# A change to a kernel

A Trainium2 kernel in raw Bass. Each change is traced through the code before it is run; then its result is given, and at the end why.

## The inputs

From the reference program:

~~~python
kernel_name = 'mk_xattn_ffn_d1_seqx_r8_9f8753'
~~~

The reference program's inputs, by name, type and shape:

~~~text
x: float32 [8, 256, 128]
ctx_512: float32 [8, 1601, 64]
L0_xattn_Wq: float32 [128, 128]
L0_xattn_bq: float32 [128]
L0_xattn_Wk: float32 [64, 128]
L0_xattn_bk: float32 [128]
L0_xattn_Wv: float32 [64, 128]
L0_xattn_bv: float32 [128]
L0_ffn_norm_weight: float32 [128]
L0_ffn_router_w: float32 [8, 128]
L0_ffn_sw1: float32 [128, 512]
L0_ffn_sb1: float32 [512]
L0_ffn_sw2: float32 [512, 128]
L0_ffn_sb2: float32 [128]
L0_ffn_ew1: float32 [8, 128, 512]
L0_ffn_eb1: float32 [8, 512]
L0_ffn_ew2: float32 [8, 512, 128]
L0_ffn_eb2: float32 [8, 128]
~~~

## The kernel

This version passes the check below. Parts that the changes do not touch are left out, as marked.

~~~python
from contextlib import ExitStack
import concourse.bass as bass
from concourse import mybir
F32 = mybir.dt.float32
F32R = mybir.dt.float32r
ALU = mybir.AluOpType
ACT = mybir.ActivationFunctionType
AX = mybir.AxisListType.X
P = 128
def wait(eng, sem, value):
    if not (isinstance(value, int) and value <= 0):
        eng.wait_ge(sem, value)
class Chain:
    def __init__(self, eng, sem):
        self.eng, self.sem, self.base, self.n = eng, sem, 0, 0
    def step(self, ins):
        ins.then_inc(self.sem, 1)
        self.n += 1
        self.eng.wait_ge(self.sem, self.base + self.n)
    def enter(self, i, per_round):
        self.first, self.per_round = self.n, per_round
        self.base = (i - 1) * per_round
    def leave(self, rounds):
        assert self.n == self.first + self.per_round, (self.n - self.first, self.per_round)
        self.base, self.n = 0, self.first + rounds * self.per_round
def xattn_moe_kernel(nc, x, ctx, Wq, bq, Wk, bk, Wv, bv, nw, router_w, sw1, sb1, sw2, sb2,
                     ew1, eb1, ew2, eb2, out):
    B, LQ, D = x.shape
    NK, KD = ctx.shape[1:]
    E, _, H = ew1.shape
    T = B * LQ
    NT = T // P
    HB = H // P
    KT = NK // P
    TAIL = NK - KT * P
    TAILE = TAIL + TAIL % 2
    NKT = KT + 1
    NE = E + 1
    CH = 512
    NC = T // CH
    BLK = NE * HB
    PAIRS = B // 2
    assert D == P and LQ == 2 * P and 2 * KD == P and T % CH == 0 and B % 2 == 0
    GROUPS = [(a, min(a + 4, NKT)) for a in range(0, NKT, 4)]
    NG = len(GROUPS)
    def tile_rows(j):
        return P if j < KT else TAIL
    xt = x.rearrange("b (s p) d -> p (b s) d", p=P)
    ot = out.rearrange("b (s p) d -> p (b s) d", p=P)
    comb_d = nc.dram_tensor("comb_scratch", (E, T), F32, kind="Internal").ap()
    with ExitStack() as st:
        def sb(name, shape, dt=F32, ctx_=None):
            return (ctx_ or st).enter_context(nc.sbuf_tensor(name, shape, dt))
        def sem(name):
            return st.enter_context(nc.semaphore(name))
        xa = sb("xa", [P, NT, D])
        xTh = sb("xTh", [P, T], F32R)
        xTl = sb("xTl", [P, T], F32R)
# ... lines 59 to 64 left out
        lgT = sb("lgT", [E, T])
        combT = sb("combT", [E, T])
        rwTh = sb("rwTh", [P, E], F32R)
        rwTl = sb("rwTl", [P, E], F32R)
        ph1 = ExitStack()
        craw = [sb(f"craw{u}", [P, NKT, KD], F32, ph1) for u in range(2)]
        cnat = [sb(f"cnat{u}", [P, NKT, 2 * KD], F32R, ph1) for u in range(2)]
        cT = [sb(f"cT{u}", [P, KT * P + TAILE], F32R, ph1) for u in range(2)]
# ... lines 73 to 76 left out
        xn = sb("xn", [P, 2, D], F32, ph1)
        yn = sb("yn", [P, 2, D], F32, ph1)
        xnT = sb("xnT", [P, LQ], F32, ph1)
        qh = sb("qh", [P, LQ], F32R, ph1)
        ql = sb("ql", [P, LQ], F32R, ph1)
        oT = sb("oT", [P, LQ], F32, ph1)
        st6 = [sb(f"st6{i}", [P, 2, 6], F32, ph1) for i in range(2)]
        mv1 = [sb(f"mv1{u}", [P, 2, 2], F32, ph1) for u in range(2)]
        mv2 = sb("mv2", [P, 2, 2], F32, ph1)
        lnt = sb("lnt", [P, 8, 2], F32, ph1)
        mhalf = sb("mhalf", [P, 2], F32, ph1)
        eps1 = sb("eps1", [P, 2], F32, ph1)
        eps2 = sb("eps2", [P, 2], F32, ph1)
        mx = sb("mx", [P, 4], F32, ph1)
        nbias = [sb(f"nbias{s}", [P, 1], F32, ph1) for s in range(2)]
# ... lines 92 to 104 left out
        bqk = sb("bqk", [P, 2], F32, ph1)
# ... lines 106 to 123 left out
        ps = st.enter_context(nc.psum_tensor("ps", [P, 8, 512], F32))
        S = ps[:, 0:4, :].rearrange("p a b -> p (a b)")
        PT = [ps[:, 4, :], ps[:, 5, :]]
        PV = ps[:, 6, 0:LQ]
        MI = ps[:, 7, :]
        x_in0, x_in1, setup_in = sem("x_in0"), sem("x_in1"), sem("setup_in")
        ctx_in = [sem("ctx_in0"), sem("ctx_in1")]
        w_in = [sem("w_in0"), sem("w_in1")]
        consts = sem("consts")
# ... lines 133 to 135 left out
        c_split = sem("c_split")
        w_split = sem("w_split")
        pool_chain, dve_chain = sem("pool_chain"), sem("dve_chain")
        stats1, stats2 = sem("stats1"), sem("stats2")
        ln1, ln2 = sem("ln1"), sem("ln2")
        cT_full, cT_out = sem("cT_full"), sem("cT_out")
        xnT_full, xnT_out = sem("xnT_full"), sem("xnT_out")
        q_full, qh_out, q_out = sem("q_full"), sem("qh_out"), sem("q_out")
        s_done = sem("s_done")
        bias_done = sem("bias_done")
        exp_done = sem("exp_done")
        pt_full, pth_out, ptl_out = sem("pt_full"), sem("pth_out"), sem("ptl_out")
        pv_done, oT_out = sem("pv_done"), sem("oT_out")
        o_done, x1_out = sem("o_done"), sem("x1_out")
        yT_full, yTh_out, yT_out = sem("yT_full"), sem("yTh_out"), sem("yT_out")
        lg_full = sem("lg_full")
        lgT_full, lgT_out = sem("lgT_full"), sem("lgT_out")
# ... lines 153 to 163 left out
            def load_ctx(b, u):
                nc.sync.dma_start(craw[u][:, 0:KT, :], ctx[b, 0:KT * P, :].rearrange("(p j) d -> p j d", j=KT)).then_inc(ctx_in[u], 16)
                nc.sync.dma_start(craw[u][0:TAIL, KT, :], ctx[b, KT * P:NK, :]).then_inc(ctx_in[u], 16)
            def load_weights(w1, w2, u):
                nc.sync.dma_start(wraw[u][:, 0:H], w1).then_inc(w_in[u], 16)
                nc.sync.dma_start(wraw[u][:, H:2 * H].rearrange("p (j o) -> p j o", j=HB),
                                  w2.rearrange("(j p) o -> p j o", p=P)).then_inc(w_in[u], 16)
# ... lines 171 to 215 left out
        def _(pool):
# ... lines 217 to 226 left out
            def split_ctx(b, k):
                pool.wait_ge(c_hi, b + 1)
                gp.tensor_tensor(cnat[k][:, :, KD:2 * KD], craw[k][:], cnat[k][:, :, 0:KD].bitcast(F32),
                                 ALU.subtract).then_inc(c_split, 1)
            def split_weights(n, e, u):
                pool.wait_ge(w_hi, n + 1)
                gp.tensor_tensor(Wl[:, e, :], wraw[u][:], Wh[:, e, :].bitcast(F32), ALU.subtract).then_inc(w_split, 1)
            def norm1(b, k, first=False):
                pool.wait_ge(stats1, b + 1)
                if not first:
                    pool.wait_ge(xnT_full, b)
                gp.tensor_tensor(lnt[:, 0, :], mv1[k][:, :, 1], eps1[:], ALU.add)
                ch.step(gp.tensor_tensor(xn[:], xa[:, bass.ts(b, 2), :],
                                         mv1[k][:, :, 0].unsqueeze(2).broadcast_to([P, 2, D]), ALU.subtract))
                ch.step(gp.tensor_tensor(lnt[:, 1, :], lnt[:, 0, :], mhalf[:], ALU.pow))
                gp.tensor_tensor(xn[:], xn[:], lnt[:, 1, :].unsqueeze(2).broadcast_to([P, 2, D]),
                                 ALU.mult).then_inc(ln1, 1)
                gp.tensor_tensor(xa[:, bass.ts(b, 2), :], xa[:, bass.ts(b, 2), :],
                                 bvB[:].unsqueeze(1).broadcast_to([P, 2, D]), ALU.add).then_inc(xb_out, 1)
            def norm2(b, k):
                pool.wait_ge(stats2, b + 1)
                if not (isinstance(b, int) and b == 0):
                    pool.wait_ge(yT_full, b)
                gp.tensor_tensor(lnt[:, 2, :], mv2[:, :, 1], eps1[:], ALU.add)
                ch.step(gp.tensor_tensor(yn[:], xa[:, bass.ts(b, 2), :],
                                         mv2[:, :, 0].unsqueeze(2).broadcast_to([P, 2, D]), ALU.subtract))
                ch.step(gp.tensor_tensor(lnt[:, 3, :], lnt[:, 2, :], mhalf[:], ALU.pow))
                ch.step(gp.tensor_tensor(lnt[:, 4, :], mv2[:, :, 1], lnt[:, 3, :], ALU.mult))
                ch.step(gp.tensor_tensor(lnt[:, 5, :], lnt[:, 4, :], lnt[:, 3, :], ALU.mult))
                ch.step(gp.tensor_tensor(lnt[:, 6, :], lnt[:, 5, :], eps2[:], ALU.add))
                ch.step(gp.tensor_tensor(lnt[:, 7, :], lnt[:, 6, :], mhalf[:], ALU.pow))
                ch.step(gp.tensor_tensor(lnt[:, 0, :], lnt[:, 7, :], lnt[:, 3, :], ALU.mult))
                gp.tensor_tensor(yn[:], yn[:], lnt[:, 0, :].unsqueeze(2).broadcast_to([P, 2, D]),
                                 ALU.mult).then_inc(ln2, 1)
            split_ctx(0, 0)
            pool.wait_ge(setup_in, 16 * 13)
            norm1(0, 0, first=True)
            def cycle(b, k, last=False):
                if not last:
                    split_ctx(b + 1, 1 - k)
                    norm1(b + 1, 1 - k)
                first = isinstance(b, int) and b == 0
                if not first:
                    norm2(b - 1, 1 - k)
                split_weights(b, E if first else b - 1, k)
            cycle(0, 0)
            cycle(1, 1)
            with pool.Fori(1, PAIRS - 1) as i:
                ch.enter(i, 2 * (2 + 7))
                cycle(2 * i, 0)
                cycle(2 * i + 1, 1)
            ch.leave(PAIRS - 2)
            cycle(B - 2, 0)
            cycle(B - 1, 1, last=True)
            split_weights(B, B - 1, 0)
            norm2(B - 1, 1)
            pool.wait_ge(yT_full, B)
            ch.step(gp.memset(lowi[:], 1.0))
            gp.affine_select(out=lowi[:], in_=lowi[:], compare_op=ALU.is_gt, fill=0.0, base=0,
# ... lines 286 to 296 left out
        def _(act):
            a = nc.scalar
            act.wait_ge(setT, 4)
            a.copy(wqT[:], ps[:, 0, 0:D]).then_inc(setT_out, 1)
            a.copy(cols[:], ps[:, 2, 0:BLK + 4]).then_inc(setT_out, 1)
            a.copy(rwT[:], ps[:, 3, 0:E]).then_inc(setT_out, 1)
            act.wait_ge(setM, 3)
            a.copy(wqk[:], ps[:, 0, 0:2 * KD + 1]).then_inc(setM_out, 1)
            def ctx_groups(b, k):
                for g, (j0, j1) in enumerate(GROUPS):
                    act.wait_ge(cT_full, NG * b + g + 1)
                    w = (j1 - j0) * P if j1 <= KT else TAILE
                    a.copy(cT[k][:, j0 * P:j0 * P + w], PT[g % 2][:, 0:w]).then_inc(cT_out, 1)
            def queries(b):
                act.wait_ge(xnT_full, b + 1)
                a.copy(xnT[:], MI[:, 0:LQ]).then_inc(xnT_out, 1)
                act.wait_ge(q_full, b + 1)
                a.activation(qh[:], MI[:, 0:LQ], ACT.Identity, bias=bqk[:, 0:1]).then_inc(qh_out, 1)
            def ctx_hi(b, k):
                wait(act, ctx_in[k], (b + (2 - k)) * 16)
                wait(act, pv_done, b - 1)
                a.copy(cnat[k][:, :, 0:KD], craw[k][:]).then_inc(c_hi, 1)
            def weights_hi(n, e, u):
                wait(act, w_in[u], (n + (2 - u)) * 16)
                a.copy(Wh[:, e, :], wraw[u][:]).then_inc(w_hi, 1)
            def exps(g, k, s):
                act.wait_ge(bias_done, g + 1)
                a.activation(probs[s][:, 0:1024], S[:, 0:1024], ACT.Exp, bias=nbias[s][:],
                             accum_out=rsum[k][:, s, 0:1]).then_inc(exp_done, 1)
                a.activation(probs[s][:, 1024:NK], S[:, 1024:NK], ACT.Exp, bias=nbias[s][:],
                             accum_out=rsum[k][:, s, 1:2]).then_inc(exp_done, 1)
            def prob_groups(g, s, ns):
                for n in ns:
                    j0, j1 = GROUPS[n]
                    act.wait_ge(pt_full, NG * g + n + 1)
                    r = tile_rows(j1 - 1)
                    a.copy(pTh[0:r, j0:j1, s * P:(s + 1) * P],
                           PT[n % 2][0:r, 0:(j1 - j0) * P].rearrange("p (a b) -> p a b", b=P)).then_inc(pth_out, 1)
            def attn_out(b):
                act.wait_ge(pv_done, b + 1)
                a.copy(oT[:], PV).then_inc(oT_out, 1)
            def normedT(b):
                act.wait_ge(yT_full, b + 1)
                a.activation(xTh[:, bass.ts(b, LQ)], MI[:, 0:LQ], ACT.Copy, scale=cols[:, NW:NW + 1]).then_inc(yTh_out, 1)
            ctx_hi(0, 0)
            ctx_groups(0, 0)
            act.wait_ge(bqk_out, 1)
            queries(0)
            exps(0, 0, 0)
            def cycle(b, k, last=False):
                first = isinstance(b, int) and b == 0
                if not last:
                    ctx_hi(b + 1, 1 - k)
                prob_groups(2 * b, 0, (0, 1))
                exps(2 * b + 1, k, 1)
                prob_groups(2 * b, 0, (2, 3))
                if not last:
                    ctx_groups(b + 1, 1 - k)
                    queries(b + 1)
                prob_groups(2 * b + 1, 1, (0, 1))
                if not last:
                    exps(2 * b + 2, 1 - k, 0)
                prob_groups(2 * b + 1, 1, (2, 3))
                weights_hi(b, E if first else b - 1, k)
                attn_out(b)
                if not first:
                    normedT(b - 1)
            cycle(0, 0)
            cycle(1, 1)
            with act.Fori(1, PAIRS - 1) as i:
                cycle(2 * i, 0)
                cycle(2 * i + 1, 1)
            cycle(B - 2, 0)
            cycle(B - 1, 1, last=True)
            weights_hi(B, B - 1, 0)
            normedT(B - 1)
            act.wait_ge(lg_full, 1)
            a.activation(pr[:].rearrange("p t e -> p (t e)"), MI[:, 0:NT * E], ACT.Exp, scale=-1.0).then_inc(nexp, 1)
            act.wait_ge(combT_full, 1)
            a.copy(combT[:], S[0:E, 0:T]).then_inc(combT_out, 1)
            def relus(c):
                for m in range(BLK):
                    j = m % HB
                    act.wait_ge(up_done, BLK * c + m + 1)
                    wait(act, split_out, BLK * c + m - 1)
                    a.activation(rl[m % 2][:], ps[:, j, :], ACT.Relu, bias=cols[:, B1 + m:B1 + m + 1]).then_inc(relu_out, 1)
# ... lines 383 to 386 left out
        def _(pe):
# ... lines 388 to 396 left out
            mm(ps[:, 1, 0:1], wk2T[:, 0:2 * KD], cols[:, BQ:BQ + 1], start=True, stop=True).then_inc(setM, 1)
            mm(ps[:, 2, 0:1], bqrep[:], cols[:, BK:BK + 1], start=True, stop=True).then_inc(setM, 1)
            def ctx_groups(b, k):
                pe.wait_ge(c_split, b + 1)
                for g, (j0, j1) in enumerate(GROUPS):
                    if g < 2:
                        wait(pe, ptl_out, NG * (2 * b - 1) - 1 + g)
                    else:
                        pe.wait_ge(cT_out, NG * b + g - 1)
                    for j in range(j0, j1):
                        r = P if j < KT else TAILE
                        last = tr(PT[g % 2][:, (j - j0) * P:(j - j0) * P + r],
                                  cnat[k][0:r, j, :].bitcast(F32), ident[0:r, 0:r])
                    last.then_inc(cT_full, 1)
            def queries(b):
                pe.wait_ge(ln1, b + 1)
                wait(pe, x1_out, b - 1)
                for s in range(2):
                    last = tr(MI[:, s * P:(s + 1) * P], xn[:, s, :], ident[:])
                last.then_inc(xnT_full, 1)
                pe.wait_ge(xnT_out, b + 1)
                mm(MI[:, 0:LQ], wqk[:, 0:2 * KD], xnT[:], start=True, stop=True)
                for s in range(2):
                    last = mm(MI[:, LQ + s:LQ + s + 1], xnT[:, s * P:(s + 1) * P], wqk[:, 2 * KD:2 * KD + 1],
                              start=True, stop=True)
                last.then_inc(q_full, 1)
            def scores(g, b, k, s):
                if s == 0:
                    pe.wait_ge(cT_out, NG * (b + 1))
                    pe.wait_ge(q_out, b + 1)
                for half in range(2):
                    wait(pe, exp_done, 2 * g - 1 + half)
                    for a0 in range(1024 * half, min(1024 * half + 1024, KT * P + TAILE), 512):
                        w = min(512, KT * P + TAILE - a0)
                        mm(S[:, a0:a0 + w], qh[:, s * P:(s + 1) * P], cT[k][:, a0:a0 + w], start=True, stop=False)
                        last = mm(S[:, a0:a0 + w], ql[:, s * P:(s + 1) * P], cT[k][:, a0:a0 + w], start=False, stop=True)
                    last.then_inc(s_done, 1)
            def turns(g, s, ns, after_ctx=False):
                if ns[0] == 0:
                    pe.wait_ge(exp_done, 2 * g + 2)
                for n in ns:
                    j0, j1 = GROUPS[n]
                    if not (after_ctx and n < 2):
                        pe.wait_ge(ptl_out, NG * g + n - 1)
                    for j in range(j0, j1):
                        r = tile_rows(j)
                        last = tr(PT[n % 2][0:r, (j - j0) * P:(j - j0 + 1) * P],
                                  probs[s][:, j * P:j * P + r], ident[:])
                    last.then_inc(pt_full, 1)
            def attend(b, k):
                wait(pe, oT_out, b)
                for n, (j0, j1) in enumerate(GROUPS):
                    pe.wait_ge(ptl_out, NG * (2 * b + 1) + n + 1)
                    for j in range(j0, j1):
                        r = tile_rows(j)
                        mm(PV, cnat[k][0:r, j, :], pTh[0:r, j, :], start=(j == 0), stop=False)
                        last = mm(PV, cnat[k][0:r, j, :], pTl[0:r, j, :], start=False, stop=(j == NKT - 1))
                last.then_inc(pv_done, 1)
            def project(b):
                pe.wait_ge(oT_out, b + 1)
                wait(pe, lgT_out, b)
                for s in range(2):
                    last = mm(MI[:, s * P:(s + 1) * P], oT[:, s * P:(s + 1) * P], wv2[:], start=True, stop=True)
                last.then_inc(o_done, 1)
            def normedT(b):
                pe.wait_ge(ln2, b + 1)
                pe.wait_ge(x1_out, b + 1)
                for s in range(2):
                    last = tr(MI[:, s * P:(s + 1) * P], yn[:, s, :], ident[:])
                last.then_inc(yT_full, 1)
            def router(b):
                pe.wait_ge(yT_out, b + 1)
                t = bass.ts(b, LQ)
                mm(MI[0:E, 0:LQ], rwTh[:], xTh[:, t], start=True, stop=False)
                mm(MI[0:E, 0:LQ], rwTh[:], xTl[:, t], start=False, stop=False)
                mm(MI[0:E, 0:LQ], rwTl[:], xTh[:, t], start=False, stop=True).then_inc(lgT_full, 1)
            ctx_groups(0, 0)
            pe.wait_ge(setM_out, 1)
            pe.wait_ge(bqk_out, 1)
            queries(0)
            scores(0, 0, 0, 0)
            def cycle(b, k, last=False):
                first = isinstance(b, int) and b == 0
                scores(2 * b + 1, b, k, 1)
                turns(2 * b, 0, (0, 1), after_ctx=first)
                if not (isinstance(b, int) and b < 2):
                    router(b - 2)
                turns(2 * b, 0, (2, 3))
                if not first:
                    project(b - 1)
                if not last:
                    ctx_groups(b + 1, 1 - k)
                    queries(b + 1)
                    scores(2 * b + 2, b + 1, 1 - k, 0)
                turns(2 * b + 1, 1, (0, 1), after_ctx=not last)
                turns(2 * b + 1, 1, (2, 3))
                attend(b, k)
                if not first:
                    normedT(b - 1)
            cycle(0, 0)
            cycle(1, 1)
            with pe.Fori(1, PAIRS - 1) as i:
                cycle(2 * i, 0)
                cycle(2 * i + 1, 1)
            cycle(B - 2, 0)
            cycle(B - 1, 1, last=True)
            router(B - 2)
            project(B - 1)
            normedT(B - 1)
            router(B - 1)
            pe.wait_ge(lgT_out, B)
            for t in range(NT):
                last = tr(MI[:, t * E:(t + 1) * E], lgT[:, t * P:(t + 1) * P], ident[0:E, 0:E])
            last.then_inc(lg_full, 1)
# ... lines 511 to 515 left out
            LAG = 3
# ... lines 517 to 546 left out
            def out_transposes(c):
                pe.wait_ge(fin_out, c + 1)
                wait(pe, outs_out, c)
                for t in range(CH // P):
                    last = tr(MI[:, t * P:(t + 1) * P], fin[:, t * P:(t + 1) * P], ident[:])
                last.then_inc(finT_full, 1)
# ... lines 553 to 570 left out
        def _(dve):
            v = nc.vector
            ch = Chain(dve, dve_chain)
            def stats(b, of):
                for s in range(2):
                    last = v.bn_stats(st6[of][:, s, :], xa[:, 2 * b + s, :])
                return last
            def moments(dst, of, done):
                for s in range(2):
                    last = v.bn_aggr(dst[:, s, :], st6[of][:, s, :])
                last.then_inc(done, 1)
            dve.wait_ge(x_in0, 16)
            for b in range(2):
                ch.step(stats(b, 0))
                moments(mv1[b], 0, stats1)
                dve.wait_ge(stats1, b + 1)
            dve.wait_ge(setT, 4)
            v.tensor_copy(wk2T[:, 0:KD], ps[:, 1, 0:KD])
            v.tensor_copy(wk2T[:, KD:2 * KD], ps[:, 1, 0:KD]).then_inc(setT_out, 1)
            dve.wait_ge(setT_out, 4)
            v.tensor_copy(wk2T[:, 2 * KD:2 * KD + 1], cols[:, BK:BK + 1]).then_inc(setT_out, 1)
# ... lines 592 to 595 left out
            v.tensor_copy(bqk[:, 0:1], ps[:, 1, 0:1])
            v.tensor_copy(bqk[:, 1:2], ps[:, 2, 0:1]).then_inc(bqk_out, 1)
            dve.wait_ge(bqk_out, 1)
            def queries(b, k):
                dve.wait_ge(qh_out, b + 1)
                v.scalar_tensor_tensor(out=ql[:], in0=MI[:, 0:LQ], scalar=bqk[:, 0:1], in1=qh[:].bitcast(F32),
                                       op0=ALU.add, op1=ALU.subtract)
                v.tensor_scalar(cq[k][:], MI[:, LQ:LQ + 2], bqk[:, 1:2], None, ALU.add).then_inc(q_out, 1)
            def row_max(g, k, s):
                dve.wait_ge(s_done, 2 * g + 1)
                v.tensor_reduce(mx[:, 0:1], S[:, 0:1024], AX, ALU.max)
                dve.wait_ge(s_done, 2 * g + 2)
                ch.step(v.tensor_reduce(mx[:, 1:2], S[:, 1024:NK], AX, ALU.max))
                ch.step(v.scalar_tensor_tensor(out=mx[:, 2:3], in0=mx[:, 0:1], scalar=mx[:, 1:2],
                                               in1=cq[k][:, s:s + 1], op0=ALU.max, op1=ALU.add))
                v.scalar_tensor_tensor(out=nbias[s][:], in0=mx[:, 2:3], scalar=-1.0, in1=cq[k][:, s:s + 1],
                                       op0=ALU.mult, op1=ALU.add).then_inc(bias_done, 1)
            def prob_groups(g, s, ns):
                for n in ns:
                    j0, j1 = GROUPS[n]
                    dve.wait_ge(pth_out, NG * g + n + 1)
                    r = tile_rows(j1 - 1)
                    part = (slice(0, r), slice(j0, j1), slice(s * P, (s + 1) * P))
                    v.tensor_tensor(pTl[part], PT[n % 2][0:r, 0:(j1 - j0) * P].rearrange("p (a b) -> p a b", b=P),
                                    pTh[part].bitcast(F32), ALU.subtract).then_inc(ptl_out, 1)
            def row_sums(b, k):
                dve.wait_ge(exp_done, 4 * b + 4)
                ch.step(v.tensor_tensor(rinv[:, 0, :], rsum[k][:, :, 0], rsum[k][:, :, 1], ALU.add))
                v.reciprocal(rinv[:, 1, :], rinv[:, 0, :]).then_inc(rinv_out, 1)
            def x1(b):
                dve.wait_ge(rinv_out, b + 1)
                dve.wait_ge(xb_out, b + 1)
                dve.wait_ge(o_done, b + 1)
                for s in range(2):
                    last = v.scalar_tensor_tensor(out=xa[:, 2 * b + s, :], in0=MI[:, s * P:(s + 1) * P],
                                                  scalar=rinv[:, 1, s:s + 1], in1=xa[:, 2 * b + s, :],
                                                  op0=ALU.mult, op1=ALU.add)
                last.then_inc(x1_out, 1)
                dve.wait_ge(x1_out, b + 1)
            def normedT(b):
                dve.wait_ge(yTh_out, b + 1)
                t = bass.ts(b, LQ)
                v.scalar_tensor_tensor(out=xTl[:, t], in0=MI[:, 0:LQ], scalar=cols[:, NW:NW + 1],
                                       in1=xTh[:, t].bitcast(F32), op0=ALU.mult, op1=ALU.subtract).then_inc(yT_out, 1)
            def router(b):
                dve.wait_ge(lgT_full, b + 1)
                v.tensor_copy(lgT[:, bass.ts(b, LQ)], MI[0:E, 0:LQ]).then_inc(lgT_out, 1)
            dve.wait_ge(x_in1, 16)
            queries(0, 0)
            row_max(0, 0, 0)
            def cycle(b, k, last=False):
                first = isinstance(b, int) and b == 0
                ahead = not last and not (isinstance(b, int) and b == B - 2)
                row_max(2 * b + 1, k, 1)
                prob_groups(2 * b, 0, (0, 1))
                if not (isinstance(b, int) and b < 2):
                    router(b - 2)
                prob_groups(2 * b, 0, (2, 3))
                if not first:
                    x1(b - 1)
                if not last:
                    queries(b + 1, 1 - k)
                if not first:
                    stats(b - 1, 1)
                if not last:
                    if not first:
                        wait(dve, ln2, b - 1)
                    row_max(2 * b + 2, 1 - k, 0)
                    if not first:
                        moments(mv2, 1, stats2)
                if ahead:
                    stats(b + 2, 0)
                prob_groups(2 * b + 1, 1, (0, 1))
                prob_groups(2 * b + 1, 1, (2, 3))
                row_sums(b, k)
                if last:
                    dve.wait_ge(ln2, b - 1)
                    moments(mv2, 1, stats2)
                if ahead:
                    moments(mv1[k], 0, stats1)
                if not first:
                    normedT(b - 1)
            cycle(0, 0)
            cycle(1, 1)
            with dve.Fori(1, PAIRS - 1) as i:
                ch.enter(i, 2 * (4 + 1))
                cycle(2 * i, 0)
                cycle(2 * i + 1, 1)
            ch.leave(PAIRS - 2)
            cycle(B - 2, 0)
            cycle(B - 1, 1, last=True)
            router(B - 2)
            x1(B - 1)
            ch.step(stats(B - 1, 1))
            dve.wait_ge(ln2, B - 1)
            moments(mv2, 1, stats2)
            normedT(B - 1)
            router(B - 1)
            dve.wait_ge(nexp, 1)
            ch.step(v.tensor_scalar(pr[:], pr[:], 1.0, None, ALU.add))
            ch.step(v.reciprocal(pr[:], pr[:]))
# ... lines 697 to 725 left out
            def finish(c):
                dve.wait_ge(down_done, BLK * (c + 1))
                dve.wait_ge(acc_out, (E - 1) * (c + 1))
                wait(dve, finT_full, c)
                v.scalar_tensor_tensor(out=fin[:], in0=ps[:, 4 + E % 3, :], scalar=cols[:, SB2:SB2 + 1], in1=acc[:],
                                       op0=ALU.add, op1=ALU.add).then_inc(fin_out, 1)
            def store(c):
                dve.wait_ge(finT_full, c + 1)
                wait(dve, out_st, 16 * c)
                v.tensor_tensor(outs[:], MI[:].rearrange("p (t d) -> p t d", d=D),
                                xa[:, bass.ts(c, CH // P), :], ALU.add).then_inc(outs_out, 1)
# ... lines 737 to 753 left out
_INS = ['x', 'ctx_512', 'L0_xattn_Wq', 'L0_xattn_bq', 'L0_xattn_Wk', 'L0_xattn_bk', 'L0_xattn_Wv', 'L0_xattn_bv',
        'L0_ffn_norm_weight', 'L0_ffn_router_w', 'L0_ffn_sw1', 'L0_ffn_sb1', 'L0_ffn_sw2', 'L0_ffn_sb2',
        'L0_ffn_ew1', 'L0_ffn_eb1', 'L0_ffn_ew2', 'L0_ffn_eb2']
_OUTS = [((8, 256, 128), 'float32')]
def kernel(**inputs):
# ... lines 759 to 764 left out
    for name in _INS:
        a = _np.ascontiguousarray(inputs[name])
        arrays[f"in_{name}_dram"] = a
        args.append(nc.dram_tensor(f"in_{name}_dram", a.shape, _mybir.dt.from_np(a.dtype), kind="ExternalInput").ap())
    for i, (shape, dtype) in enumerate(_OUTS):
        dt = _mybir.dt.from_np(_np.dtype(dtype))
        args.append(nc.dram_tensor(f"out_{i}_dram", shape, dt, kind="ExternalOutput").ap())
# ... lines 772 to 776 left out
~~~

## The check

Each version is built for the chip and then run in the instruction-level simulator with its race detector on. The run must end, and the outputs must be finite and agree with the reference within bounds. A version can fail by a data race, a semaphore race, a deadlock, NaN or inf, wrong values, a read of memory that it has not written, or a refusal by the build. The simulator fills memory that was never written with NaN and refuses most reads of bytes that still belong to an earlier tile.

## Change 1, to the kernel above

~~~diff
--- before.py
+++ after.py
@@ -77,15 +77,17 @@
         xn = sb("xn", [P, 2, D], F32, ph1)
         yn = sb("yn", [P, 2, D], F32, ph1)
         xnT = sb("xnT", [P, LQ], F32, ph1)
-        qh = sb("qh", [P, LQ], F32R, ph1)
-        ql = sb("ql", [P, LQ], F32R, ph1)
+        qh = [sb(f"qh{u}", [P, LQ], F32R, ph1) for u in range(2)]
+        ql = [sb(f"ql{u}", [P, LQ], F32R, ph1) for u in range(2)]
         oT = sb("oT", [P, LQ], F32, ph1)
-        st6 = [sb(f"st6{i}", [P, 2, 6], F32, ph1) for i in range(2)]
-        mv1 = [sb(f"mv1{u}", [P, 2, 2], F32, ph1) for u in range(2)]
+        st6 = sb("st6", [P, NT, 6], F32, ph1)
+        st6b = sb("st6b", [P, 2, 6], F32, ph1)
+        mv1 = sb("mv1", [P, NT, 2], F32, ph1)
+        rstd1 = sb("rstd1", [P, 2, NT], F32, ph1)
         mv2 = sb("mv2", [P, 2, 2], F32, ph1)
         lnt = sb("lnt", [P, 8, 2], F32, ph1)
-        mhalf = sb("mhalf", [P, 2], F32, ph1)
-        eps1 = sb("eps1", [P, 2], F32, ph1)
+        mhalf = sb("mhalf", [P, NT], F32, ph1)
+        eps1 = sb("eps1", [P, NT], F32, ph1)
         eps2 = sb("eps2", [P, 2], F32, ph1)
         mx = sb("mx", [P, 4], F32, ph1)
         nbias = [sb(f"nbias{s}", [P, 1], F32, ph1) for s in range(2)]
@@ -126,6 +128,7 @@
         PT = [ps[:, 4, :], ps[:, 5, :]]
         PV = ps[:, 6, 0:LQ]
         MI = ps[:, 7, :]
+        CT = [ps[:, 6, :], ps[:, 7, :]]
         x_in0, x_in1, setup_in = sem("x_in0"), sem("x_in1"), sem("setup_in")
         ctx_in = [sem("ctx_in0"), sem("ctx_in1")]
         w_in = [sem("w_in0"), sem("w_in1")]
@@ -136,7 +139,7 @@
         c_split = sem("c_split")
         w_split = sem("w_split")
         pool_chain, dve_chain = sem("pool_chain"), sem("dve_chain")
-        stats1, stats2 = sem("stats1"), sem("stats2")
+        stats1, stats2_out = sem("stats1"), sem("stats2_out")
         ln1, ln2 = sem("ln1"), sem("ln2")
         cT_full, cT_out = sem("cT_full"), sem("cT_out")
         xnT_full, xnT_out = sem("xnT_full"), sem("xnT_out")
@@ -231,55 +234,55 @@
             def split_weights(n, e, u):
                 pool.wait_ge(w_hi, n + 1)
                 gp.tensor_tensor(Wl[:, e, :], wraw[u][:], Wh[:, e, :].bitcast(F32), ALU.subtract).then_inc(w_split, 1)
-            def norm1(b, k, first=False):
-                pool.wait_ge(stats1, b + 1)
-                if not first:
-                    pool.wait_ge(xnT_full, b)
-                gp.tensor_tensor(lnt[:, 0, :], mv1[k][:, :, 1], eps1[:], ALU.add)
-                ch.step(gp.tensor_tensor(xn[:], xa[:, bass.ts(b, 2), :],
-                                         mv1[k][:, :, 0].unsqueeze(2).broadcast_to([P, 2, D]), ALU.subtract))
-                ch.step(gp.tensor_tensor(lnt[:, 1, :], lnt[:, 0, :], mhalf[:], ALU.pow))
-                gp.tensor_tensor(xn[:], xn[:], lnt[:, 1, :].unsqueeze(2).broadcast_to([P, 2, D]),
+            def norm1(b):
+                wait(pool, xnT_full, b)
+                t = bass.ts(b, 2)
+                ch.step(gp.tensor_tensor(xn[:], xa[:, t, :], mv1[:, t, 0:1].broadcast_to([P, 2, D]), ALU.subtract))
+                gp.tensor_tensor(xn[:], xn[:], rstd1[:, 1, t].unsqueeze(2).broadcast_to([P, 2, D]),
                                  ALU.mult).then_inc(ln1, 1)
-                gp.tensor_tensor(xa[:, bass.ts(b, 2), :], xa[:, bass.ts(b, 2), :],
+                gp.tensor_tensor(xa[:, t, :], xa[:, t, :],
                                  bvB[:].unsqueeze(1).broadcast_to([P, 2, D]), ALU.add).then_inc(xb_out, 1)
-            def norm2(b, k):
-                pool.wait_ge(stats2, b + 1)
-                if not (isinstance(b, int) and b == 0):
-                    pool.wait_ge(yT_full, b)
-                gp.tensor_tensor(lnt[:, 2, :], mv2[:, :, 1], eps1[:], ALU.add)
+            def norm2(b):
+                pool.wait_ge(stats2_out, b + 1)
+                wait(pool, yT_full, b)
+                gp.tensor_tensor(lnt[:, 2, :], mv2[:, :, 1], eps1[:, 0:2], ALU.add)
                 ch.step(gp.tensor_tensor(yn[:], xa[:, bass.ts(b, 2), :],
                                          mv2[:, :, 0].unsqueeze(2).broadcast_to([P, 2, D]), ALU.subtract))
-                ch.step(gp.tensor_tensor(lnt[:, 3, :], lnt[:, 2, :], mhalf[:], ALU.pow))
+                ch.step(gp.tensor_tensor(lnt[:, 3, :], lnt[:, 2, :], mhalf[:, 0:2], ALU.pow))
                 ch.step(gp.tensor_tensor(lnt[:, 4, :], mv2[:, :, 1], lnt[:, 3, :], ALU.mult))
                 ch.step(gp.tensor_tensor(lnt[:, 5, :], lnt[:, 4, :], lnt[:, 3, :], ALU.mult))
                 ch.step(gp.tensor_tensor(lnt[:, 6, :], lnt[:, 5, :], eps2[:], ALU.add))
-                ch.step(gp.tensor_tensor(lnt[:, 7, :], lnt[:, 6, :], mhalf[:], ALU.pow))
+                ch.step(gp.tensor_tensor(lnt[:, 7, :], lnt[:, 6, :], mhalf[:, 0:2], ALU.pow))
                 ch.step(gp.tensor_tensor(lnt[:, 0, :], lnt[:, 7, :], lnt[:, 3, :], ALU.mult))
                 gp.tensor_tensor(yn[:], yn[:], lnt[:, 0, :].unsqueeze(2).broadcast_to([P, 2, D]),
                                  ALU.mult).then_inc(ln2, 1)
             split_ctx(0, 0)
+            pool.wait_ge(stats1, 1)
+            ch.step(gp.tensor_tensor(rstd1[:, 0, :], mv1[:, :, 1], eps1[:], ALU.add))
+            ch.step(gp.tensor_tensor(rstd1[:, 1, :], rstd1[:, 0, :], mhalf[:], ALU.pow))
             pool.wait_ge(setup_in, 16 * 13)
-            norm1(0, 0, first=True)
-            def cycle(b, k, last=False):
-                if not last:
+            norm1(0)
+            norm1(1)
+            def cycle(b, k):
+                if not (isinstance(b, int) and b == B - 1):
                     split_ctx(b + 1, 1 - k)
-                    norm1(b + 1, 1 - k)
-                first = isinstance(b, int) and b == 0
-                if not first:
-                    norm2(b - 1, 1 - k)
-                split_weights(b, E if first else b - 1, k)
+                if not (isinstance(b, int) and b >= B - 2):
+                    norm1(b + 2)
+                if not (isinstance(b, int) and b < 2):
+                    norm2(b - 2)
+                split_weights(b, E if isinstance(b, int) and b == 0 else b - 1, k)
             cycle(0, 0)
             cycle(1, 1)
             with pool.Fori(1, PAIRS - 1) as i:
-                ch.enter(i, 2 * (2 + 7))
+                ch.enter(i, 2 * (1 + 7))
                 cycle(2 * i, 0)
                 cycle(2 * i + 1, 1)
             ch.leave(PAIRS - 2)
             cycle(B - 2, 0)
-            cycle(B - 1, 1, last=True)
+            cycle(B - 1, 1)
             split_weights(B, B - 1, 0)
-            norm2(B - 1, 1)
+            norm2(B - 2)
+            norm2(B - 1)
             pool.wait_ge(yT_full, B)
             ch.step(gp.memset(lowi[:], 1.0))
             gp.affine_select(out=lowi[:], in_=lowi[:], compare_op=ALU.is_gt, fill=0.0, base=0,
@@ -302,16 +305,18 @@
             a.copy(rwT[:], ps[:, 3, 0:E]).then_inc(setT_out, 1)
             act.wait_ge(setM, 3)
             a.copy(wqk[:], ps[:, 0, 0:2 * KD + 1]).then_inc(setM_out, 1)
-            def ctx_groups(b, k):
-                for g, (j0, j1) in enumerate(GROUPS):
+            def ctx_groups(b, k, gs):
+                for g in gs:
+                    j0, j1 = GROUPS[g]
                     act.wait_ge(cT_full, NG * b + g + 1)
                     w = (j1 - j0) * P if j1 <= KT else TAILE
-                    a.copy(cT[k][:, j0 * P:j0 * P + w], PT[g % 2][:, 0:w]).then_inc(cT_out, 1)
-            def queries(b):
+                    a.copy(cT[k][:, j0 * P:j0 * P + w], CT[g % 2][:, 0:w]).then_inc(cT_out, 1)
+            def queriesT(b):
                 act.wait_ge(xnT_full, b + 1)
                 a.copy(xnT[:], MI[:, 0:LQ]).then_inc(xnT_out, 1)
+            def queries(b, k):
                 act.wait_ge(q_full, b + 1)
-                a.activation(qh[:], MI[:, 0:LQ], ACT.Identity, bias=bqk[:, 0:1]).then_inc(qh_out, 1)
+                a.activation(qh[k][:], MI[:, 0:LQ], ACT.Identity, bias=bqk[:, 0:1]).then_inc(qh_out, 1)
             def ctx_hi(b, k):
                 wait(act, ctx_in[k], (b + (2 - k)) * 16)
                 wait(act, pv_done, b - 1)
@@ -339,36 +344,44 @@
                 act.wait_ge(yT_full, b + 1)
                 a.activation(xTh[:, bass.ts(b, LQ)], MI[:, 0:LQ], ACT.Copy, scale=cols[:, NW:NW + 1]).then_inc(yTh_out, 1)
             ctx_hi(0, 0)
-            ctx_groups(0, 0)
+            ctx_groups(0, 0, range(NG))
             act.wait_ge(bqk_out, 1)
-            queries(0)
+            for b in range(2):
+                queriesT(b)
+                queries(b, b)
             exps(0, 0, 0)
-            def cycle(b, k, last=False):
-                first = isinstance(b, int) and b == 0
+            def cycle(b, k):
+                last = isinstance(b, int) and b == B - 1
                 if not last:
                     ctx_hi(b + 1, 1 - k)
                 prob_groups(2 * b, 0, (0, 1))
+                if not last:
+                    ctx_groups(b + 1, 1 - k, (0, 1))
                 exps(2 * b + 1, k, 1)
+                if not last:
+                    ctx_groups(b + 1, 1 - k, (2, 3))
                 prob_groups(2 * b, 0, (2, 3))
-                if not last:
-                    ctx_groups(b + 1, 1 - k)
-                    queries(b + 1)
                 prob_groups(2 * b + 1, 1, (0, 1))
                 if not last:
                     exps(2 * b + 2, 1 - k, 0)
+                more = not (isinstance(b, int) and b >= B - 2)
                 prob_groups(2 * b + 1, 1, (2, 3))
-                weights_hi(b, E if first else b - 1, k)
+                if more:
+                    queriesT(b + 2)
+                    queries(b + 2, k)
+                weights_hi(b, E if isinstance(b, int) and b == 0 else b - 1, k)
                 attn_out(b)
-                if not first:
-                    normedT(b - 1)
+                if not (isinstance(b, int) and b < 2):
+                    normedT(b - 2)
             cycle(0, 0)
             cycle(1, 1)
             with act.Fori(1, PAIRS - 1) as i:
                 cycle(2 * i, 0)
                 cycle(2 * i + 1, 1)
             cycle(B - 2, 0)
-            cycle(B - 1, 1, last=True)
+            cycle(B - 1, 1)
             weights_hi(B, B - 1, 0)
+            normedT(B - 2)
             normedT(B - 1)
             act.wait_ge(lg_full, 1)
             a.activation(pr[:].rearrange("p t e -> p (t e)"), MI[:, 0:NT * E], ACT.Exp, scale=-1.0).then_inc(nexp, 1)
@@ -399,21 +412,26 @@
             def ctx_groups(b, k):
                 pe.wait_ge(c_split, b + 1)
                 for g, (j0, j1) in enumerate(GROUPS):
-                    if g < 2:
-                        wait(pe, ptl_out, NG * (2 * b - 1) - 1 + g)
-                    else:
+                    if g == 0:
+                        wait(pe, oT_out, b - 1)
+                    elif g == 1 and not (isinstance(b, int) and b == 0):
+                        wait(pe, q_out, b + 1)
+                        wait(pe, yT_out, b - 3)
+                    elif g > 1:
                         pe.wait_ge(cT_out, NG * b + g - 1)
                     for j in range(j0, j1):
                         r = P if j < KT else TAILE
-                        last = tr(PT[g % 2][:, (j - j0) * P:(j - j0) * P + r],
+                        last = tr(CT[g % 2][:, (j - j0) * P:(j - j0) * P + r],
                                   cnat[k][0:r, j, :].bitcast(F32), ident[0:r, 0:r])
                     last.then_inc(cT_full, 1)
-            def queries(b):
+            def queriesT(b):
                 pe.wait_ge(ln1, b + 1)
-                wait(pe, x1_out, b - 1)
+                wait(pe, x1_out, b - 2)
+                wait(pe, q_out, b)
                 for s in range(2):
                     last = tr(MI[:, s * P:(s + 1) * P], xn[:, s, :], ident[:])
                 last.then_inc(xnT_full, 1)
+            def queries(b):
                 pe.wait_ge(xnT_out, b + 1)
                 mm(MI[:, 0:LQ], wqk[:, 0:2 * KD], xnT[:], start=True, stop=True)
                 for s in range(2):
@@ -422,89 +440,109 @@
                 last.then_inc(q_full, 1)
             def scores(g, b, k, s):
                 if s == 0:
-                    pe.wait_ge(cT_out, NG * (b + 1))
                     pe.wait_ge(q_out, b + 1)
-                for half in range(2):
-                    wait(pe, exp_done, 2 * g - 1 + half)
-                    for a0 in range(1024 * half, min(1024 * half + 1024, KT * P + TAILE), 512):
-                        w = min(512, KT * P + TAILE - a0)
-                        mm(S[:, a0:a0 + w], qh[:, s * P:(s + 1) * P], cT[k][:, a0:a0 + w], start=True, stop=False)
-                        last = mm(S[:, a0:a0 + w], ql[:, s * P:(s + 1) * P], cT[k][:, a0:a0 + w], start=False, stop=True)
-                    last.then_inc(s_done, 1)
-            def turns(g, s, ns, after_ctx=False):
+                for n, (j0, j1) in enumerate(GROUPS):
+                    if n % 2 == 0:
+                        wait(pe, exp_done, 2 * g - 1 + n // 2)
+                    if s == 0:
+                        pe.wait_ge(cT_out, NG * b + n + 1)
+                    a0 = j0 * P
+                    w = (j1 - j0) * P if j1 <= KT else TAILE
+                    mm(S[:, a0:a0 + w], qh[k][:, s * P:(s + 1) * P], cT[k][:, a0:a0 + w], start=True, stop=False)
+                    last = mm(S[:, a0:a0 + w], ql[k][:, s * P:(s + 1) * P], cT[k][:, a0:a0 + w], start=False, stop=True)
+                    if n % 2 == 1:
+                        last.then_inc(s_done, 1)
+            def turns(g, s, ns):
                 if ns[0] == 0:
                     pe.wait_ge(exp_done, 2 * g + 2)
                 for n in ns:
                     j0, j1 = GROUPS[n]
-                    if not (after_ctx and n < 2):
-                        pe.wait_ge(ptl_out, NG * g + n - 1)
+                    wait(pe, ptl_out, NG * g + n - 1)
                     for j in range(j0, j1):
                         r = tile_rows(j)
                         last = tr(PT[n % 2][0:r, (j - j0) * P:(j - j0 + 1) * P],
                                   probs[s][:, j * P:j * P + r], ident[:])
                     last.then_inc(pt_full, 1)
-            def attend(b, k):
-                wait(pe, oT_out, b)
-                for n, (j0, j1) in enumerate(GROUPS):
+            def attend(b, k, ns):
+                for n in ns:
+                    j0, j1 = GROUPS[n]
                     pe.wait_ge(ptl_out, NG * (2 * b + 1) + n + 1)
+                    if n == 0:
+                        wait(pe, oT_out, b)
+                        pe.wait_ge(cT_out, ctx_copied(b))
                     for j in range(j0, j1):
                         r = tile_rows(j)
                         mm(PV, cnat[k][0:r, j, :], pTh[0:r, j, :], start=(j == 0), stop=False)
                         last = mm(PV, cnat[k][0:r, j, :], pTl[0:r, j, :], start=False, stop=(j == NKT - 1))
-                last.then_inc(pv_done, 1)
+                if ns[-1] == NG - 1:
+                    last.then_inc(pv_done, 1)
+            def ctx_copied(b):
+                return NG * B if isinstance(b, int) and b == B - 1 else NG * (b + 2)
             def project(b):
                 pe.wait_ge(oT_out, b + 1)
-                wait(pe, lgT_out, b)
+                wait(pe, yT_out, b - 1)
                 for s in range(2):
                     last = mm(MI[:, s * P:(s + 1) * P], oT[:, s * P:(s + 1) * P], wv2[:], start=True, stop=True)
                 last.then_inc(o_done, 1)
-            def normedT(b):
+            def normedT(b, queries_read, projections_read):
                 pe.wait_ge(ln2, b + 1)
-                pe.wait_ge(x1_out, b + 1)
+                pe.wait_ge(q_out, queries_read)
+                pe.wait_ge(x1_out, projections_read)
+                wait(pe, yT_out, b)
                 for s in range(2):
                     last = tr(MI[:, s * P:(s + 1) * P], yn[:, s, :], ident[:])
                 last.then_inc(yT_full, 1)
-            def router(b):
-                pe.wait_ge(yT_out, b + 1)
-                t = bass.ts(b, LQ)
-                mm(MI[0:E, 0:LQ], rwTh[:], xTh[:, t], start=True, stop=False)
-                mm(MI[0:E, 0:LQ], rwTh[:], xTl[:, t], start=False, stop=False)
-                mm(MI[0:E, 0:LQ], rwTl[:], xTh[:, t], start=False, stop=True).then_inc(lgT_full, 1)
+            def router(c):
+                t = slice(c * CH, (c + 1) * CH)
+                mm(S[0:E, t], rwTh[:], xTh[:, t], start=True, stop=False)
+                mm(S[0:E, t], rwTh[:], xTl[:, t], start=False, stop=False)
+                return mm(S[0:E, t], rwTl[:], xTh[:, t], start=False, stop=True)
             ctx_groups(0, 0)
             pe.wait_ge(setM_out, 1)
             pe.wait_ge(bqk_out, 1)
-            queries(0)
+            pe.wait_ge(cT_out, NG)
+            for b in range(2):
+                queriesT(b)
+                queries(b)
             scores(0, 0, 0, 0)
-            def cycle(b, k, last=False):
+            def cycle(b, k):
                 first = isinstance(b, int) and b == 0
+                last = isinstance(b, int) and b == B - 1
+                more = not (isinstance(b, int) and b >= B - 2)
                 scores(2 * b + 1, b, k, 1)
-                turns(2 * b, 0, (0, 1), after_ctx=first)
-                if not (isinstance(b, int) and b < 2):
-                    router(b - 2)
+                turns(2 * b, 0, (0, 1))
+                if not last:
+                    ctx_groups(b + 1, 1 - k)
                 turns(2 * b, 0, (2, 3))
+                if not last:
+                    scores(2 * b + 2, b + 1, 1 - k, 0)
+                turns(2 * b + 1, 1, (0, 1))
                 if not first:
                     project(b - 1)
-                if not last:
-                    ctx_groups(b + 1, 1 - k)
-                    queries(b + 1)
-                    scores(2 * b + 2, b + 1, 1 - k, 0)
-                turns(2 * b + 1, 1, (0, 1), after_ctx=not last)
                 turns(2 * b + 1, 1, (2, 3))
-                attend(b, k)
-                if not first:
-                    normedT(b - 1)
+                if more:
+                    queriesT(b + 2)
+                attend(b, k, (0, 1))
+                if more:
+                    queries(b + 2)
+                attend(b, k, (2, 3))
+                if not (isinstance(b, int) and b < 2):
+                    normedT(b - 2, b + 3 if more else B, b)
             cycle(0, 0)
             cycle(1, 1)
             with pe.Fori(1, PAIRS - 1) as i:
                 cycle(2 * i, 0)
                 cycle(2 * i + 1, 1)
             cycle(B - 2, 0)
-            cycle(B - 1, 1, last=True)
-            router(B - 2)
+            cycle(B - 1, 1)
             project(B - 1)
-            normedT(B - 1)
-            router(B - 1)
-            pe.wait_ge(lgT_out, B)
+            normedT(B - 2, B, B)
+            normedT(B - 1, B, B)
+            pe.wait_ge(yT_out, B)
+            for c in range(NC):
+                last = router(c)
+            last.then_inc(lgT_full, 1)
+            pe.wait_ge(lgT_out, 1)
             for t in range(NT):
                 last = tr(MI[:, t * E:(t + 1) * E], lgT[:, t * P:(t + 1) * P], ident[0:E, 0:E])
             last.then_inc(lg_full, 1)
@@ -571,19 +609,22 @@
         def _(dve):
             v = nc.vector
             ch = Chain(dve, dve_chain)
-            def stats(b, of):
+            def stats2(b):
                 for s in range(2):
-                    last = v.bn_stats(st6[of][:, s, :], xa[:, 2 * b + s, :])
+                    last = v.bn_stats(st6b[:, s, :], xa[:, 2 * b + s, :])
                 return last
-            def moments(dst, of, done):
+            def moments2():
                 for s in range(2):
-                    last = v.bn_aggr(dst[:, s, :], st6[of][:, s, :])
-                last.then_inc(done, 1)
+                    last = v.bn_aggr(mv2[:, s, :], st6b[:, s, :])
+                last.then_inc(stats2_out, 1)
             dve.wait_ge(x_in0, 16)
-            for b in range(2):
-                ch.step(stats(b, 0))
-                moments(mv1[b], 0, stats1)
-                dve.wait_ge(stats1, b + 1)
+            dve.wait_ge(x_in1, 16)
+            for t in range(NT):
+                last = v.bn_stats(st6[:, t, :], xa[:, t, :])
+            ch.step(last)
+            for t in range(NT):
+                last = v.bn_aggr(mv1[:, t, :], st6[:, t, :])
+            last.then_inc(stats1, 1)
             dve.wait_ge(setT, 4)
             v.tensor_copy(wk2T[:, 0:KD], ps[:, 1, 0:KD])
             v.tensor_copy(wk2T[:, KD:2 * KD], ps[:, 1, 0:KD]).then_inc(setT_out, 1)
@@ -598,7 +639,7 @@
             dve.wait_ge(bqk_out, 1)
             def queries(b, k):
                 dve.wait_ge(qh_out, b + 1)
-                v.scalar_tensor_tensor(out=ql[:], in0=MI[:, 0:LQ], scalar=bqk[:, 0:1], in1=qh[:].bitcast(F32),
+                v.scalar_tensor_tensor(out=ql[k][:], in0=MI[:, 0:LQ], scalar=bqk[:, 0:1], in1=qh[k][:].bitcast(F32),
                                        op0=ALU.add, op1=ALU.subtract)
                 v.tensor_scalar(cq[k][:], MI[:, LQ:LQ + 2], bqk[:, 1:2], None, ALU.add).then_inc(q_out, 1)
             def row_max(g, k, s):
@@ -637,44 +678,33 @@
                 t = bass.ts(b, LQ)
                 v.scalar_tensor_tensor(out=xTl[:, t], in0=MI[:, 0:LQ], scalar=cols[:, NW:NW + 1],
                                        in1=xTh[:, t].bitcast(F32), op0=ALU.mult, op1=ALU.subtract).then_inc(yT_out, 1)
-            def router(b):
-                dve.wait_ge(lgT_full, b + 1)
-                v.tensor_copy(lgT[:, bass.ts(b, LQ)], MI[0:E, 0:LQ]).then_inc(lgT_out, 1)
-            dve.wait_ge(x_in1, 16)
-            queries(0, 0)
+            for b in range(2):
+                queries(b, b)
             row_max(0, 0, 0)
-            def cycle(b, k, last=False):
+            def cycle(b, k):
                 first = isinstance(b, int) and b == 0
-                ahead = not last and not (isinstance(b, int) and b == B - 2)
+                last = isinstance(b, int) and b == B - 1
+                later = not (isinstance(b, int) and b < 2)
+                if later:
+                    wait(dve, ln2, b - 2)
                 row_max(2 * b + 1, k, 1)
+                if later:
+                    moments2()
                 prob_groups(2 * b, 0, (0, 1))
-                if not (isinstance(b, int) and b < 2):
-                    router(b - 2)
                 prob_groups(2 * b, 0, (2, 3))
+                if not last:
+                    row_max(2 * b + 2, 1 - k, 0)
+                prob_groups(2 * b + 1, 1, (0, 1))
                 if not first:
                     x1(b - 1)
-                if not last:
-                    queries(b + 1, 1 - k)
+                prob_groups(2 * b + 1, 1, (2, 3))
                 if not first:
-                    stats(b - 1, 1)
-                if not last:
-                    if not first:
-                        wait(dve, ln2, b - 1)
-                    row_max(2 * b + 2, 1 - k, 0)
-                    if not first:
-                        moments(mv2, 1, stats2)
-                if ahead:
-                    stats(b + 2, 0)
-                prob_groups(2 * b + 1, 1, (0, 1))
-                prob_groups(2 * b + 1, 1, (2, 3))
+                    stats2(b - 1)
+                if not (isinstance(b, int) and b >= B - 2):
+                    queries(b + 2, k)
                 row_sums(b, k)
-                if last:
-                    dve.wait_ge(ln2, b - 1)
-                    moments(mv2, 1, stats2)
-                if ahead:
-                    moments(mv1[k], 0, stats1)
-                if not first:
-                    normedT(b - 1)
+                if later:
+                    normedT(b - 2)
             cycle(0, 0)
             cycle(1, 1)
             with dve.Fori(1, PAIRS - 1) as i:
@@ -683,14 +713,17 @@
                 cycle(2 * i + 1, 1)
             ch.leave(PAIRS - 2)
             cycle(B - 2, 0)
-            cycle(B - 1, 1, last=True)
-            router(B - 2)
+            cycle(B - 1, 1)
+            dve.wait_ge(ln2, B - 2)
+            moments2()
+            normedT(B - 2)
             x1(B - 1)
-            ch.step(stats(B - 1, 1))
+            ch.step(stats2(B - 1))
             dve.wait_ge(ln2, B - 1)
-            moments(mv2, 1, stats2)
+            moments2()
             normedT(B - 1)
-            router(B - 1)
+            dve.wait_ge(lgT_full, 1)
+            v.tensor_copy(lgT[:], S[0:E, 0:T]).then_inc(lgT_out, 1)
             dve.wait_ge(nexp, 1)
             ch.step(v.tensor_scalar(pr[:], pr[:], 1.0, None, ALU.add))
             ch.step(v.reciprocal(pr[:], pr[:]))
~~~

### Trace

1. The diff, in order.
   - Buffers: `qh`/`ql` become pairs. `st6`, `mv1`, `mhalf` and `eps1` widen to NT. `st6b` and `rstd1` are new. `CT` names banks 6 and 7.
   - Semaphores: `stats2` becomes `stats2_out`.
   - Pool: one `rstd1` computation up front, `norm1` two batches ahead, `norm2` two behind, per-round count 2*(1+7).
   - ACT: `ctx_groups` split in halves and read from `CT`; `queriesT`/`queries` split and two ahead; `normedT` two behind.
   - PE: new waits in `ctx_groups`, `queriesT`, `project`, `attend`, `normedT`; scores run by group; the router moves to the end, into S.
   - DVE: all `st6`/`mv1` statistics first, `moments2` one cycle later, `normedT(b - 2)`, new tail.

2. Sizes. The output shape gives B=8, LQ=256, T=2048, NT=16, NC=4. The code's pairs (0,1),(2,3) imply NG=4. Growth is about 2 KiB for the second `qh`/`ql` and well under 1 KiB for the rest.

3. Do the chain counts hold? Pool: `norm1` has one `ch.step`; `norm2` has seven (yn, rows 3, 4, 5, 6, 7, 0). Two cycles give 16 = 2*(1+7). DVE: `row_max` has two steps, run twice, and `row_sums` one, so 2*(4+1) still holds. Both asserts pass.

4. Are the new statistics written before use? DVE waits for `x_in0` and `x_in1`, steps the sixteen `bn_stats`, and increments `stats1` on the last `bn_aggr`. Pool waits `stats1 >= 1`, then computes `rstd1` with a step after each op. `norm1` adds `bvB` into `xa` only after that, so no raw x is lost. The fills of `mhalf` and `eps1` are in omitted lines and are not judged.

5. Bank 6, shared by `CT[0]` and `PV`. `ctx_groups(b+1)` group 0 waits `oT_out >= b`, so ACT has read the PV of b-1. Group 2 waits for the copy of group 0. `attend(b)` waits `cT_out >= 4*(b+2)`, so all four copies of b+1 are done. At b=7 it waits 32, the total. Bank 6 is ordered.

6. Bank 7, shared by `CT[1]` and MI, middle cycle b=4. `ctx_groups(5)` group 1 waits `q_out >= 6` (queries(5) read) and `yT_out >= 2` (normedT(1) read, issued in cycle 3). `project(3)` follows scores(10), which waited for all `cT_out` of batch 5, 24. `queriesT(6)` waits `x1_out >= 4`, which is x1(3), placed earlier in DVE cycle 4. `normedT(2, 7, 4)` waits `q_out >= 7` and `x1_out >= 4`; DVE supplies both before its own `normedT(2)`. Every consumer has finished before the next writer.

7. Could `qh[k]` be overwritten while scores still read it? `queries(b+2, k)` on ACT waits `q_full >= b+3`, which PE raises after scores(2b+1). Matmuls complete in program order, so the last reader is done. `ql[k]` follows `qh_out`. `cq[k]` is rewritten on DVE after row_max(2b+1).

8. First cycles. PE has `ctx_groups(0)`, then `queriesT(0)`, `queries(0)`, `queriesT(1)`. Pool's `norm1(1)` waits `xnT_full >= 1`, met by `queriesT(0)`. PE's second pass waits `ln1 >= 2` and `q_out >= 1`; DVE's `queries(0, 0)` gives the latter. Nothing circular here.

9. Norm2 pipeline in the loop, b=4. DVE waits `ln2 >= 2` (norm2(1), Pool cycle 3), then `moments2` for batch 2 raises `stats2_out` to 3. Pool's `norm2(2)` waits 3 and `yT_full >= 2`. PE's normedT(2) waits `ln2 >= 3`. All are reachable.

10. The tail, with counts. After cycle 7, DVE has run x1 for batches 0 to 6: cycle 0 skips it and cycles 1 to 7 run `x1(b - 1)`. So `x1_out` = 7. normedT ran for 0 to 5 in cycles 2 to 7, so `yT_full` = `yTh_out` = `yT_out` = 6.
    - DVE tail: `dve.wait_ge(ln2, B - 2)` (6, from norm2(5)), `moments2()` (`stats2_out` = 7), then `normedT(B - 2)`, and only then `x1(B - 1)`.
    - PE tail: `project(B - 1)` waits `oT_out >= 8` and `yT_out >= 6`, then `normedT(B - 2, B, B)`.

11. Can PE's normedT(6) start? Its first three waits are `pe.wait_ge(ln2, b + 1)` = 7, satisfied by Pool's `norm2(B - 2)`; `pe.wait_ge(q_out, queries_read)` = 8, satisfied in cycle 5; and `pe.wait_ge(x1_out, projections_read)` with `projections_read` = B = 8. The counter stands at 7. The eighth increment belongs to `x1(7)` on DVE.

12. Can DVE reach `x1(7)`? It is stopped in `normedT(6)` at `dve.wait_ge(yTh_out, b + 1)` = 7. That increment is ACT's `normedT(B - 2)`, which first waits `yT_full >= 7`. PE raises `yT_full` to 7 only after the wait of step 11. The ring is PE on `x1_out`, DVE on `yTh_out`, ACT on `yT_full`. Each engine stays in its own order at a wait, and no printed line elsewhere increments these three.

13. Is the final router a further problem? It writes `S[0:E, t]`, one bank per chunk, after all exps were waited for (`exp_done >= 32` in the last turns), and DVE copies it on `lgT_full`. It looks ordered, but it lies behind the ring.

14. Weighing. The loop's bank sharing and counts close. The tail closes a three-engine cycle on every schedule, because the final project's reader `x1(7)` is queued behind a `normedT(6)` that PE refuses to issue until that reader is done. The forecast is a hang after the last cycle, with no race or wrong value met first on the printed lines.

Verdict before the run: it deadlocks (chance of passing: 3 in 100).

### Result

The version deadlocked.

~~~text
DeadlockException: Deadlock detected!
simulate(): machine quiescent with 12 timeline(s) still parked — deadlock:
  Core 0: DVE waits for ACT, ACT waits for PE, PE waits for DVE.
  The program has branches, so an instruction said to be still to come may never run.
  Core 0: DVE is stuck at I-3421 (TensorScalarPtr, kernel.py:679): yTh_out (Sem140) is 6 and must be >= 7. ACT I-917 (Activation, kernel.py:345) would add 1, but ACT is stuck at it; 1 more instruction would add to it.
  Core 0: ACT is stuck at I-917 (Activation, kernel.py:345): yT_full (Sem139) is 6 and must be >= 7. PE I-2122 (Matmult, kernel.py:493) would add 1, but comes 2 instructions after I-2120, where PE is stuck; 1 more instruction would add to it.
  Core 0: PE is stuck at I-2120 (EventSemaphore, just before kernel.py:493): x1_out (Sem138) is 7 and must be >= 8. DVE I-3426 (TensorScalarPtr
~~~

## Trying a fix

Step 12 found this ring: DVE holds at `yTh_out` 6 of 7, ACT at `yT_full` 6 of 7, PE at `x1_out` 7 of 8; the message is cut inside DVE I-3426. DVE's tail must issue `x1(B - 1)` first, because lowering PE's wait would expose MI.

~~~diff
--- before.py
+++ after.py
@@ -717,6 +717,6 @@
             dve.wait_ge(ln2, B - 2)
             moments2()
+            x1(B - 1)
             normedT(B - 2)
-            x1(B - 1)
             ch.step(stats2(B - 1))
             dve.wait_ge(ln2, B - 1)
~~~

`x1(7)` needs `o_done` 8, which `project(7)` gives after `oT_out` 8 and `yT_out` 6, both free of the ring. `x1_out` then reaches 8, and `normedT(6)` runs on PE, ACT and DVE in turn. `moments2()` for batch 6 stays in front, so Pool's `norm2(6)` still starts. The step count is unchanged. The main risk is the final router and the left-out lines behind it, which the hang kept from running. Chance of passing: 86 in 100.

The patched version passed the check.

The pass confirms that moving `x1(B - 1)` up opens the ring and that the final router runs in the simulator; the patched version was not run on a chip. The patch cures the fault and gives up nothing, since PE already asks for `x1_out` 8 before `normedT(6)`. "must issue `x1(B - 1)` first" is too strong: PE could instead transpose batch 6 before `project(7)`, with both waits adjusted, an order not run.

## Why change 1 failed

The rule comes from the code: an in-order engine cannot wait for something that depends on its own later instruction. Before the change, DVE ran `normedT(B - 2)` inside its last cycle, after `x1(B - 2)`, and PE asked there only for that projection's reader. The tail then ran `x1(B - 1)` ahead of `normedT(B - 1)`, so no engine waited on its own later work.

A chip would hang too (not run); the Trainium skill's page on debugging hangs lists an unsatisfiable set of semaphore waits as a cause.

The trace in hindsight. Steps 10 to 12 decided it, and they hold. Recounted: the chain totals 16 and 10, `cT_out` 24 and 32, `q_out` 8 in cycle 5, and `stats2_out` 3 in cycle 4 and 7 in the tail. The deadlock shows that the run got through the loop and the last cycles, which supports steps 3, 8 and 9. The final router of step 13 was not reached in the failing run; the patched version, which leaves it alone, supports its order in the simulator. The fills of `mhalf` and `eps1`, left open in step 4, are supported in that same way.

To carry over. When a software pipeline is shifted by a batch and its epilogue rewritten by hand, write the tail of every engine side by side with counter values and check that each wait's increment is not queued behind something that depends on that wait.
